# A change to a kernel

A Trainium2 kernel in Tile. Each change is traced through the code before it is run; then its result is given, and at the end why.

## The inputs

From the reference program:

~~~python
kernel_name = 'mk_xattn_seq_d4_seqx_r4_b4bd35'
~~~

The reference program's inputs, by name, type and shape:

~~~text
x: float32 [4, 512, 512]
ctx_2048: float32 [4, 512, 512]
mask_Bx1xSxS2_ff0: float32 [4, 1, 512, 512]
mask_BxS2_ik0: int32 [4, 512]
L0_xattn_Wq: float32 [512, 512]
L0_xattn_bq: float32 [512]
L0_xattn_Wk: float32 [512, 128]
L0_xattn_bk: float32 [128]
L0_xattn_Wv: float32 [512, 128]
L0_xattn_bv: float32 [128]
L0_xattn_Wo: float32 [512, 512]
L0_xattn_bo: float32 [512]
L0_xattn_gamma: float32 [512]
L0_xattn_beta: float32 [512]
L1_xattn_ln1_w: float32 [512]
L1_xattn_ln1_b: float32 [512]
L1_xattn_ln2_w: float32 [512]
L1_xattn_ln2_b: float32 [512]
L1_xattn_maa_x: float32 [512]
L1_xattn_maa_w: float32 [512]
L1_xattn_maa_k: float32 [512]
L1_xattn_maa_v: float32 [512]
L1_xattn_maa_r: float32 [512]
L1_xattn_maa_g: float32 [512]
L1_xattn_maa_w1: float32 [512, 160]
L1_xattn_maa_w2: float32 [5, 32, 512]
L1_xattn_time_decay: float32 [512]
L1_xattn_decay_w1: float32 [512, 64]
L1_xattn_decay_w2: float32 [64, 512]
L1_xattn_faaaa: float32 [32, 16, 1]
L1_xattn_Wr: float32 [512, 512]
L1_xattn_Wk: float32 [512, 512]
L1_xattn_Wv: float32 [512, 512]
L1_xattn_Wg: float32 [512, 512]
L1_xattn_Wo: float32 [512, 512]
L1_xattn_gn_w: float32 [512]
L1_xattn_gn_b: float32 [512]
L1_xattn_fmaa_k: float32 [512]
L1_xattn_fmaa_r: float32 [512]
L1_xattn_fWk: float32 [512, 512]
L1_xattn_fWr: float32 [512, 512]
L1_xattn_fWv: float32 [512, 512]
L2_xattn_ln1_w: float32 [512]
L2_xattn_ln1_b: float32 [512]
L2_xattn_ln2_w: float32 [512]
L2_xattn_ln2_b: float32 [512]
L2_xattn_maa_x: float32 [512]
L2_xattn_maa_w1: float32 [512, 160]
L2_xattn_maa_w2: float32 [5, 32, 512]
L2_xattn_maa_stack: float32 [5, 512]
L2_xattn_time_decay: float32 [512]
L2_xattn_decay_w1: float32 [512, 64]
L2_xattn_decay_w2: float32 [64, 512]
L2_xattn_faaaa: float32 [32, 16]
L2_xattn_Wr: float32 [512, 512]
L2_xattn_Wk: float32 [512, 512]
L2_xattn_Wv: float32 [512, 512]
L2_xattn_Wg: float32 [512, 512]
L2_xattn_Wo: float32 [512, 512]
L2_xattn_gn_w: float32 [512]
L2_xattn_gn_b: float32 [512]
L2_xattn_ffn_maa_k: float32 [512]
L2_xattn_ffn_maa_r: float32 [512]
L2_xattn_ffn_Wk: float32 [512, 512]
L2_xattn_ffn_Wr: float32 [512, 512]
L2_xattn_ffn_Wv: float32 [512, 512]
L3_xattn_q_w: float32 [512, 512]
L3_xattn_q_b: float32 [512]
L3_xattn_kv_w: float32 [512, 1024]
L3_xattn_kv_b: float32 [1024]
L3_xattn_out_w: float32 [512, 512]
L3_xattn_out_b: float32 [512]
L3_xattn_postnorm_w: float32 [512]
L3_xattn_mlp_w1: float32 [512, 2048]
L3_xattn_mlp_b1: float32 [2048]
L3_xattn_mlp_w2: float32 [2048, 512]
L3_xattn_mlp_b2: float32 [512]
~~~

## The kernel

This version passes the check below. Parts that the changes do not touch are left out, as marked.

~~~python
from contextlib import ExitStack
import concourse.bass as bass
import concourse.tile as tile
from concourse import mybir
from concourse._compat import with_exitstack
from concourse.masks import make_identity
F32 = mybir.dt.float32
I32 = mybir.dt.int32
AF = mybir.ActivationFunctionType
ALU = mybir.AluOpType
AX = mybir.AxisListType
PSUM = bass.MemoryType.PSUM
P = 128
B, L, C = 4, 512, 512
KC = C // P
LT = L // P
HS = 16
TS = 256
BUFS = {"mix": 4, "cx": 3}
NW = 4
NVEC = 15
(V_MAAX, V_MAA, V_DECAY, V_LN1W, V_LN1B, V_GNW, V_GNB, V_LN2W, V_LN2B, V_FK, V_FR) = (
# ... lines 23 to 25 left out
def tile_xattn_rwkv_perceiver(ctx: ExitStack, tc: tile.TileContext, t: dict, out: bass.AP):
    nc = tc.nc
    const = ctx.enter_context(tc.tile_pool(name="const", bufs=1))
    xpool = ctx.enter_context(tc.tile_pool(name="xres", bufs=1))
    wpool = ctx.enter_context(tc.tile_pool(name="w", bufs=NW))
    ident = const.tile([P, P], F32, name="ident")
    make_identity(nc, ident)
    mhalf = const.tile([P, TS // 4], F32, name="mhalf")
    nc.gpsimd.memset(mhalf, -0.5)
    def group_mask(n, name):
        g = P // n
        m = const.tile([P, n], F32, name=name)
        nc.gpsimd.memset(m, 1.0)
        nc.gpsimd.affine_select(
            out=m, in_=m, compare_op=ALU.is_ge, fill=0.0, base=0, pattern=[[-g, n]], channel_multiplier=1
        )
        nc.gpsimd.affine_select(
            out=m, in_=m, compare_op=ALU.is_ge, fill=0.0, base=g - 1, pattern=[[g, n]], channel_multiplier=-1
        )
        return m
    mask16 = group_mask(8, "mask16")
    xn = [[xpool.tile([P, C], F32, name=f"x_{b}_{lt}") for lt in range(LT)] for b in range(B)]
    def load_w(src, name):
        w = wpool.tile([P, KC, C], F32, tag="w", name=name)
        nc.sync.dma_start(w, src.rearrange("(k p) n -> p k n", p=P))
        return w
    def row_bcast(pool, src, n, name):
        r = pool.tile([P, n], F32, name=name)
        nc.sync.dma_start(r, src[None, :].to_broadcast([P, n]))
        return r
    def mm(ps, pairs):
        for i, (lhsT, rhs) in enumerate(pairs):
            nc.tensor.matmul(ps, lhsT, rhs, start=(i == 0), stop=(i == len(pairs) - 1))
    def inv_sqrt(pool, var, n, scale, eps, tag):
        r = pool.tile([P, n], F32, tag=tag, name=tag)
        nc.vector.tensor_scalar(r, var, scale, eps, ALU.mult, ALU.add)
        nc.gpsimd.tensor_tensor(r, r, mhalf[:, :n], ALU.pow)
        return r
    def layer_norm(pool, tiles, eps, dst):
        n = len(tiles)
        mv = pool.tile([P, n, 2], F32, tag="ln_mv", name="ln_mv")
        for i, x in enumerate(tiles):
            st = pool.tile([P, 6], F32, tag="ln_st", name="ln_st", bufs=2)
            nc.vector.bn_stats(st, x)
            nc.vector.bn_aggr(mv[:, i, :], st)
        rstd = inv_sqrt(pool, mv[:, :, 1], n, 1.0, eps, "ln_rs")
        for i, x in enumerate(tiles):
            nc.vector.tensor_scalar(dst[i], x, mv[:, i, 0:1], rstd[:, i : i + 1], ALU.subtract, ALU.mult)
    psum = {}
    def psum_tile(shape, name):
        pool, tag = psum["p"]
        return pool.tile(shape, F32, tag=tag, name=name)
    def layer0(ahead, ep):
        NG, NKV, HD = 4, 8, 16
        NR = 4
        with (
            tc.tile_pool(name="l0c", bufs=1) as cp,
            tc.tile_pool(name="l0b", bufs=2) as bp,
            tc.tile_pool(name="l0s", bufs=2) as sp,
            tc.tile_pool(name="l0ps", bufs=7, space=PSUM) as ps_s,
            tc.tile_pool(name="l0po", bufs=1, space=PSUM) as ps_o,
        ):
            wk = cp.tile([P, KC, P], F32, name="wk")
            nc.sync.dma_start(wk, t["L0_Wk"].rearrange("(k p) n -> p k n", p=P))
            bk = cp.tile([P, 1], F32, name="bk")
            nc.sync.dma_start(bk, t["L0_bk"][:, None])
            bq = cp.tile([P, NG], F32, name="bq")
# ... lines 93 to 95 left out
            pm2 = cp.tile([P, 2], F32, name="pm2")
            nc.vector.tensor_reduce(pm2, par, AX.X, ALU.add)
            bkm = cp.tile([P, 2], F32, name="bkm")
            nc.vector.tensor_scalar(bkm, pm2, bk, None, ALU.mult)
            one2 = cp.tile([P, 2], F32, name="one2")
# ... lines 101 to 105 left out
            mxs = cp.tile([P, 2, LT, P], F32, name="mxs")
            nc.gpsimd.memset(mxs, 0.0)
            st = {}
            FIRST, PIECE, TURN, SUMS, LAST = range(5)
            def halves(ps, pairs):
                for i, (lhsT, rhs) in enumerate(pairs):
                    if i == len(pairs) // 2:
                        yield 1, PIECE
                    nc.tensor.matmul(ps, lhsT, rhs, start=(i == 0), stop=(i == len(pairs) - 1))
            def loads(b):
                nonlocal wq, wv, bv
                d = st[b] = {"q": [None] * NG, "nm": [None] * LT, "nmT": [None] * LT, "o2": None}
                cT = d["cT"] = wpool.tile([P, KC, L], F32, tag="w", name="cT")
# ... lines 119 to 122 left out
                xT = d["xT"] = wpool.tile([P, KC, L], F32, tag="w", name="xT")
                nc.sync.dma_start(xT, t["xT"][:, b * L : (b + 1) * L].rearrange("(k p) n -> p k n", p=P))
                if wv is None:
                    wv = cp.tile([P, KC, P], F32, name="wv")
# ... lines 127 to 129 left out
            def mask(b, lt):
                nm = st[b]["nm"][lt] = bp.tile([P, L], F32, tag="nm", name="nm", bufs=5)
                nc.sync.dma_start(nm, t["mask0"][b, 0, lt * P : (lt + 1) * P, :])
            def residual(b):
                nonlocal wo, bo, gamma, beta
                if wo is None:
                    wo = load_w(t["L0_Wo"], "l0_wo")
                    bo = row_bcast(cp, t["L0_bo"], C, "bo")
                    gamma = row_bcast(cp, t["L0_gamma"], C, "gamma")
                    beta = row_bcast(cp, t["L0_beta"], C, "beta")
                for lt in range(LT):
                    nc.sync.dma_start(xn[b][lt], t["x"][b, lt * P : (lt + 1) * P, :])
                st[b]["rows"] = bo, gamma, beta
            def rows_again(b):
                rows = wpool.tile([P, KC, C], F32, tag="w", name="rows")
                for i, n in enumerate(("bo", "gamma", "beta")):
                    nc.sync.dma_start(rows[:, i], t["L0_" + n][None, :].to_broadcast([P, C]))
                st[b]["rows"] = rows[:, 0], rows[:, 1], rows[:, 2]
                st[b]["o3"] = sp.tile([P, LT, KC, P], F32, tag="aT", name="o3s", bufs=5)
            def keys(b):
                d = st[b]
                km = d["km"] = bp.tile([P, 2, L], F32, tag="km", name="km")
                pk = ps_s.tile([P, L], F32, tag="s", name="pk")
                yield from halves(pk, [(wk[:, k, :], d["cT"][:, k, :]) for k in range(KC)])
                for a in range(2):
                    nc.scalar.activation(
                        km[:, a, :], pk, AF.Identity, bias=bkm[:, a : a + 1], scale=pm2[:, a : a + 1]
                    )
            def vals(b):
                d = st[b]
                vp = d["vp"] = bp.tile([P, LT, NKV, 2 * HD], F32, tag="vp", name="vp")
                nc.gpsimd.memset(vp, 0.0)
                nc.gpsimd.memset(vp[:, :, :, HD : HD + 1], 1.0)
                pv = ps_s.tile([P, LT, NKV, HD], F32, tag="s", name="pv")
                for s in range(LT):
# ... lines 165 to 174 left out
            def query(b, g):
                d = st[b]
                q = d["q"][g] = bp.tile([P, L], F32, tag="q", name="q", bufs=3)
                pq = ps_s.tile([P, L], F32, tag="s", name="pq")
                yield from halves(pq, [(wq[:, k, g * P : (g + 1) * P], d["xT"][:, k, :]) for k in range(KC)])
                nc.scalar.activation(q, pq, AF.Identity, bias=bq[:, g : g + 1], scale=0.25)
            def maskT(b, s):
                d = st[b]
                pt = ps_s.tile([P, L], F32, tag="s", name="ptm")
                for lt in range(LT):
                    nc.tensor.transpose(pt[:, lt * P : (lt + 1) * P], d["nm"][lt][:, s * P : (s + 1) * P], ident)
                nmT = d["nmT"][s] = bp.tile([P, L], F32, tag="nmT", name="nmT", bufs=5)
                nc.scalar.copy(nmT, pt)
            def scores(u):
# ... lines 189 to 191 left out
                for r in range(NR):
                    rs = slice(32 * r, 32 * r + 32)
                    psc = ps_s.tile([P, L], F32, tag="s", name="psc")
                    nc.tensor.matmul(
                        psc,
                        d["q"][g][rs, lt * P : (lt + 1) * P],
                        d["km"][rs, a, :],
                        start=True,
                        stop=True,
                        tile_position=(32 * r, 0),
                    )
                    ps.append(psc)
                for r in range(NR):
                    sc = sp.tile([P, L], F32, tag="sc", name="sc", bufs=1)
                    c = 32 * r + HD * (1 - a)
                    nc.vector.tensor_tensor_reduce(
                        sc, ps[r], d["nm"][lt], 1.0, -3.0e38, ALU.add, ALU.max, mxs[:, a, lt, c : c + 1]
                    )
            def lowered(u):
                b, g, a, _ = u
                d = st[b]
                pt = ps_s.tile([P, LT, P], F32, tag="s", name="pmx")
                for lt in range(LT):
                    nc.tensor.transpose(pt[:, lt, :], mxs[:, a, lt, :], ident)
                q2 = d["q2", a] = sp.tile([P, L], F32, tag="q2", name="q2")
                nc.vector.tensor_tensor(q2, d["q"][g], pt.rearrange("p l q -> p (l q)"), ALU.subtract)
            def turned(u, s, aT):
                b, g, a, _ = u
                d = st[b]
                w = sp.tile([P, NR, L], F32, tag="aT", name="aT", bufs=5)
                aT.append(w)
                nmT = d["nmT"][s]
                n = NR if u == units[-1] else 1
                for r in range(NR):
                    rs = slice(32 * r, 32 * r + 32)
                    pst = ps_s.tile([P, L], F32, tag="s", name="pst")
                    nc.tensor.matmul(
                        pst,
                        d["km"][rs, a, s * P : (s + 1) * P],
                        d["q2", a][rs, :],
                        start=True,
                        stop=True,
                        tile_position=(32 * r, 0),
                    )
                    if r < n:
                        nc.vector.tensor_tensor(w[:, r, :], pst, nmT, ALU.add)
                    else:
                        nc.scalar.copy(w[:, r, :], pst)
                if n < NR:
                    nc.gpsimd.tensor_tensor(
                        w[:, n:, :], w[:, n:, :], nmT[:, None, :].to_broadcast([P, NR - n, L]), ALU.add
                    )
            def weights(s, aT):
                w = aT[s].rearrange("p r l -> p (r l)")
                nc.scalar.activation(w, w, AF.Exp)
            def values(u, aT, po, s):
                b, g, a, _ = u
                for r in range(NR):
                    nc.tensor.matmul(
                        po[32 * r : 32 * r + 32, :],
                        st[b]["vp"][:, s, 2 * r + a, :],
                        aT[s][:, r, :],
                        start=(s == 0),
                        stop=(s == LT - 1),
                        tile_position=(0, 32 * r),
                    )
            def outputs(u, po):
                b, g, a, _ = u
                d = st[b]
                o1 = sp.tile([P, L], F32, tag="o1", name="o1")
                nc.scalar.copy(o1, po)
                yield 1, PIECE
                pn = ps_s.tile([P, LT, NR, 2 * HD], F32, tag="s", name="pn")
                for lt in range(LT):
                    nc.tensor.transpose(
                        pn[:, lt].rearrange("p r d -> p (r d)"), o1[:, lt * P : (lt + 1) * P], ident
                    )
                yield 0, LAST
                if d["o2"] is None:
                    d["o2"] = [
                        sp.tile([P, NR, 2, NG, HD], F32, tag="o2", name="o2", bufs=2 * LT) for _ in range(LT)
                    ]
                rs = sp.tile([P, LT, NR], F32, tag="rs", name="rs")
                nc.vector.reciprocal(rs, pn[:, :, :, HD])
                for lt in range(LT):
                    nc.vector.tensor_tensor(
                        d["o2"][lt][:, :, a, g, :],
                        pn[:, lt, :, :HD],
                        rs[:, lt, :, None].to_broadcast([P, NR, HD]),
                        ALU.mult,
                    )
            def finish(b, lt):
                x = xn[b][lt]
                bo, gamma, beta = st[b]["rows"]
                final = b + 1 == B
                nc.gpsimd.tensor_tensor(x, x, bo, ALU.add)
                o2 = st[b]["o2"][lt].rearrange("p r a g d -> p (r a g d)")
                pt = ps_s.tile([P, KC, P], F32, tag="s", name="pt2")
                for k in range(KC):
                    nc.tensor.transpose(pt[:, k, :], o2[:, k * P : (k + 1) * P], ident)
                y = st[b]["o3"][:, lt] if final else sp.tile([P, KC, P], F32, tag="o1", name="o3")
                nc.scalar.copy(y, pt)
                yield (1 + lt if final else 2), PIECE
                pp = ps_s.tile([P, C], F32, tag="s", name="pp")
                pairs = [(y[:, k, :], wo[:, k, :]) for k in range(KC)]
                if final:
                    mm(pp, pairs)
                else:
                    yield from halves(pp, pairs)
                yield 0, LAST
                nc.vector.tensor_tensor(x, pp, x, ALU.add)
                if not final:
                    yield 1, LAST
                mv = ep.tile([P, 2, 2], F32, tag="mv_mix", name="ln_mv")[:, 0]
                s6 = ep.tile([P, 6], F32, tag="ln_st", name="ln_st", bufs=4)
                nc.vector.bn_stats(s6, x)
                nc.vector.bn_aggr(mv, s6)
                rstd = inv_sqrt(ep, mv[:, 1:2], 1, 1.0, 1e-6, "rs_mix")
                yield 1, LAST
                nc.vector.tensor_scalar(x, x, mv[:, 0:1], rstd, ALU.subtract, ALU.mult)
                nc.gpsimd.tensor_tensor(x, x, gamma, ALU.mult)
                nc.gpsimd.tensor_tensor(x, x, beta, ALU.add)
            units = [(b, g, a, lt) for b in range(B) for g in range(NG) for a in range(2) for lt in range(LT)]
            NU = len(units) // B
            todo = {}
            def later(i, ph, f, *args):
                todo.setdefault((i, ph), []).append(lambda: f(*args))
            def spread(i, gen):
                at = next(gen, None)
                if at:
                    later(i + at[0], at[1], spread, i + at[0], gen)
            def piece(i, f, *args):
                later(i, PIECE, lambda: spread(i, f(*args)))
            def values_of(u, aT, s, box):
                if s == 0:
                    box.append(ps_o.tile([P, L], F32, tag="o", name="po"))
                values(u, aT, box[0], s)
            def outputs_of(i, u, box):
                spread(i, outputs(u, box[0]))
            for b in range(B):
                o = b * NU
                ld = loads(b)
                if b == 0:
                    for _ in ld:
                        pass
                    for lt in range(LT):
                        mask(b, lt)
                    for gen in (keys(b), query(b, 0)):
                        for _ in gen:
                            pass
                    piece(0, vals, b)
                    for s in range(LT):
                        later(1 + s, PIECE, maskT, b, s)
                else:
                    later(o - 29, LAST, next, ld)
                    later(o - 16, LAST, next, ld)
                    piece(o - 14, keys, b)
                    piece(o - 10, vals, b)
                    piece(o - 4, query, b, 0)
                    for s in range(LT):
                        later(o - 4 + s, LAST, mask, b, s)
                        later(o + 2 + s, PIECE, maskT, b, s)
                later(o + 2, LAST, residual, b)
                for g in range(1, NG):
                    piece(o + (2, 6, 14)[g - 1], query, b, g)
                for lt in range(LT):
                    n = o + NU + (10 + LT * lt if b + 1 < B else 11)
                    piece(n, finish, b, lt)
            later((B - 1) * NU + 27, LAST, rows_again, B - 1)
            psum["p"] = ps_s, "s"
            next(ahead)
            later(NU + 2, LAST, next, ahead)
            for n in range(6):
                later((B - 1) * NU + (17, 18, 19, 20, 22, 24)[n], PIECE if n in (2, 5) else LAST, next, ahead)
            for i in range(len(units) + 20):
                if i < len(units):
                    u = units[i]
                    scores(u)
                    if u[3] == LT - 1:
# ... lines 371 to 381 left out
    def recurrent(lp, ep):
        NI = 4
        NT = TS // P
        units = [(li, b, hf) for li in (1, 2) for b in range(B) for hf in range(L // TS)]
        orders = {1: "wkvrg", 2: "kwvrg"}
        G = 2 * NI
        TP = TS // 2
        EARLY, SOON, MID, LATE = range(4)
        mp = sp = pvr = pyp = W = A = None
        k32 = group_mask(32, "k32")
        ksel = lp.tile([P, 4, 32], F32, name="ksel")
        nc.vector.tensor_copy(ksel, k32[:, None, :].to_broadcast([P, 4, 32]))
        kself = ksel.rearrange("p a h -> p (a h)")
        g32 = lp.tile([P, 32], F32, name="g32")
        nc.vector.tensor_reduce(g32, ident.rearrange("p (a h) -> p h a", a=4), AX.X, ALU.add)
        gm32 = lp.tile([P, 32], F32, name="gm32")
        nc.vector.tensor_scalar(gm32, g32, 1.0 / HS, None, ALU.mult)
        vsel = lp.tile([P, 32, 4], F32, name="vsel")
        nc.vector.tensor_copy(vsel, g32[:, :, None].to_broadcast([P, 32, 4]))
        vself = vsel.rearrange("p h a -> p (h a)")
        gsel = lp.tile([P, 4, 32], F32, name="gsel")
        nc.vector.tensor_copy(gsel, g32[:, None, :].to_broadcast([P, 4, 32]))
        gself = gsel.rearrange("p a h -> p (a h)")
        gmean = lp.tile([P, P], F32, name="gmean")
        nc.vector.tensor_scalar(gmean, gself, 1.0 / HS, None, ALU.mult)
        rp = lp.tile([P, TS], F32, name="rp")
        nc.gpsimd.memset(rp, 0.0)
        stT = lp.tile([P, KC, B, 2], F32, name="stT")
        nc.sync.dma_start(stT, t["stT"].rearrange("(k p) b r -> p k b r", p=P))
        yield
        small = {}
        def load_small(li):
            n = f"L{li}_"
            d = small[li] = {}
            vec = d["vec"] = lp.tile([P, KC, NVEC], F32, tag="vec", name=n + "vec", bufs=2)
            nc.sync.dma_start(vec, t[n + "vec"].rearrange("(k p) v -> p k v", p=P))
            vk = d["vk"] = lp.tile([P, NI, NVEC], F32, tag="veck", name=n + "veck", bufs=2)
            nc.sync.dma_start(vk, t[n + "vec"].rearrange("(p i) v -> p i v", i=NI))
            u = d["u"] = lp.tile([P, NI], F32, tag="u", name=n + "u", bufs=2)
            nc.sync.dma_start(u, t[n + "u"].rearrange("h (a i) -> (h a) i", i=NI))
            vp = lp.tile([P, NI, NVEC], F32, tag="vecp", name=n + "vecp", bufs=1)
# ... lines 423 to 426 left out
            gn = d["gn"] = lp.tile([P, NI, 2], F32, tag="gnv", name=n + "gn", bufs=2)
            nc.vector.tensor_scalar(gn, vp[:, :, V_GNW : V_GNB + 1], 0.5, None, ALU.mult)
            w1 = d["w1"] = lp.tile([P, KC, 160], F32, tag="w1", name=n + "w1")
            nc.sync.dma_start(w1, t[n + "maa_w1"].rearrange("(k p) n -> p k n", p=P))
            w2 = d["w2"] = lp.tile([P, C], F32, tag="w2", name=n + "w2")
            nc.sync.dma_start(w2, t[n + "maa_w2"][0:4].rearrange("f d c -> (f d) c"))
            dw1 = d["dw1"] = lp.tile([P, KC, 64], F32, tag="dw1", name=n + "dw1")
            nc.sync.dma_start(dw1, t[n + "decay_w1"].rearrange("(k p) n -> p k n", p=P))
            dw2 = d["dw2"] = lp.tile([96, C], F32, tag="dw2", name=n + "dw2")
# ... lines 436 to 439 left out
        def perm(w, i):
            return w.rearrange("p (m i) -> p i m", i=NI)[:, i]
        def flat(a):
            return a.rearrange("p a l -> p (a l)")
        def pairs(a):
            return a.rearrange("p i (m o) -> p i o m", o=2)
        def firsts(a):
            return a[:, :, :TP]
        def seconds(a):
            return a[:, :, TP:]
        def stats(tag, tiles):
            mv = ep.tile([P, NT, 2], F32, tag="mv_" + tag, name="ln_mv")
            for i, x in enumerate(tiles):
                s6 = ep.tile([P, 6], F32, tag="ln_st", name="ln_st", bufs=4)
                nc.vector.bn_stats(s6, x)
                nc.vector.bn_aggr(mv[:, i, :], s6)
            nm = mv[:, :, 0]
            nc.vector.tensor_scalar(nm, nm, -1.0, None, ALU.mult)
            rstd = inv_sqrt(ep, mv[:, :, 1], NT, 1.0, 1e-5, "rs_" + tag)
            nc.gpsimd.tensor_tensor(nm, nm, rstd, ALU.mult)
            return nm, rstd
        def scaled(tag, tiles, nm, rstd):
            if mp:
                z = mp.tile([P, NT, C], F32, tag=tag, name="z", bufs=BUFS[tag])
            else:
                z = wpool.tile([P, 2, NT, C], F32, tag="w", name="z0")[:, 0]
            for i, x in enumerate(tiles):
                nc.scalar.activation(
                    z[:, i], x, AF.Identity, bias=nm[:, i : i + 1], scale=rstd[:, i : i + 1]
                )
            return z
        def turned(z, vec, xa, wi, bi):
            for k in range(0, KC, 2):
                pt = psum_tile([P, 2, NT, P], "ptn")
                for a in range(2):
                    for i in range(NT):
                        nc.tensor.transpose(pt[:, a, i, :], z[:, i, (k + a) * P : (k + a + 1) * P], ident)
                for a in range(2):
                    nc.scalar.activation(
                        xa[:, k + a],
                        pt[:, a].rearrange("p i l -> p (i l)"),
                        AF.Identity,
                        bias=vec[:, k + a, bi : bi + 1],
                        scale=vec[:, k + a, wi : wi + 1],
                    )
        def added(dst, src):
            nc.gpsimd.dma_start(dst, src, accum_op=ALU.add)
        def shift(sx, cur, before):
            nc.gpsimd.tensor_tensor(sx[:, :, 1:], cur[:, :, : TS - 1], cur[:, :, 1:], ALU.subtract)
            nc.gpsimd.tensor_tensor(sx[:, :, 0], before, cur[:, :, 0], ALU.subtract)
        st = {}
        def mixes(q):
            li, b, hf = units[q]
            n = f"L{li}_"
            if li not in small:
# ... lines 495 to 499 left out
            cur = lp.tile([P, KC, TS], F32, tag="xa", name="xa")
# ... lines 501 to 506 left out
            last = d["last"] = ep.tile([P, KC], F32, tag="last", name="last")
            nc.scalar.copy(last, cur[:, :, TS - 1])
            yield -11 if q == 1 else -9, MID
            if mp:
                sx = mp.tile([P, KC, TS], F32, tag="sx", name="sx", bufs=1)
            else:
                both = wpool.tile([P, 2, KC, TS], F32, tag="w", name="sx0")
# ... lines 514 to 516 left out
            if mp:
                mix = mp.tile([P, KC, TS], F32, tag="mix", name="mixx", bufs=BUFS["mix"])
# ... lines 519 to 523 left out
            th = lp.tile([P, 2, TS], F32, tag="th", name="th")
# ... lines 525 to 539 left out
            def second(pair):
                for x in pair:
                    ms[x] = mp.tile([P, KC, TS], F32, tag="mix", name="mix_" + x, bufs=BUFS["mix"])
                for k in range(0, KC, 2):
                    pms = {x: psum_tile([P, 2, TS], "pmm") for x in pair}
                    for a in range(2):
                        for x in pair:
                            f = order.index(x)
                            r, w = (32 * f, c["w2"]) if f < 4 else (64, c["dw2"])
                            nc.tensor.matmul(
                                pms[x][:, a, :],
                                w[r : r + 32, (k + a) * P : (k + a + 1) * P],
                                th[r : r + 32, f // 4, :],
                                start=True,
                                stop=True,
                                tile_position=(r, 0),
                            )
# ... lines 557 to 562 left out
            def mixed(pair):
                for x in pair:
                    nc.vector.tensor_tensor(ms[x], ms[x], sx, ALU.mult)
                    if q:
                        added(ms[x], cur)
                    else:
                        nc.vector.tensor_tensor(ms[x], ms[x], cur, ALU.add)
            def product(x):
                dst = d[x] = mp.tile(full, F32, tag="o_" + x, name="o_" + x, bufs=1 if x == "v" else 2)
# ... lines 572 to 604 left out
            def gated():
                for dst, pm in gates:
                    nc.vector.scalar_tensor_tensor(dst, dst, 1.0, pm, ALU.add, ALU.mult)
# ... lines 608 to 614 left out
            if hf == 0:
                S = d["S"] = sp.tile([P, NI, HS], F32, tag="S", name="S")
# ... lines 617 to 622 left out
            td = sp.tile([64, TS], F32, tag="td", name="td", bufs=1)
# ... lines 624 to 626 left out
            w = d["w"] = mp.tile(full, F32, tag="o_w", name="o_w", bufs=1)
# ... lines 628 to 646 left out
            else:
                ruk = mp.tile(full, F32, tag="mix", name="ruk", bufs=BUFS["mix"])
# ... lines 649 to 652 left out
            if q > 0:
                ruk = mp.tile(full, F32, tag="mix", name="ruk", bufs=BUFS["mix"])
# ... lines 655 to 659 left out
            k, r = d["k"], d["r"]
            nc.gpsimd.tensor_tensor(ruk, ruk, k, ALU.mult)
            rk = mp.tile([P, NI, TP], F32, tag="rk", name="rk", bufs=1)
            nc.vector.tensor_tensor(rk, seconds(r), firsts(k), ALU.mult)
            D = d["D"] = mp.tile([P, NI, TP], F32, tag="D", name="D", bufs=1)
# ... lines 665 to 677 left out
            al = sp.tile([P, TS], F32, tag="al", name="al", bufs=1)
# ... lines 679 to 684 left out
            y = d["y"] = mp.tile(full, F32, tag="y", name="y")
            nc.gpsimd.tensor_tensor(y, d["v"], al[:, None, :].to_broadcast(full), ALU.mult)
            nc.gpsimd.tensor_tensor(seconds(y), seconds(y), rk, ALU.add)
            if q == 0:
                product("g")
# ... lines 690 to 692 left out
        def repeated(q, e):
            vr = vrs[q, e] = pvr.tile([P, 4, 2, TS], F32, tag="vr", name="vr")
            v = st[q]["v"]
            for a in range(4):
                rs = slice(32 * a, 32 * a + 32)
                nc.tensor.matmul(
                    vr[:, a].rearrange("p f l -> p (f l)"),
                    vself[rs],
                    flat(v[rs, 2 * e : 2 * e + 2, :]),
                    start=True,
                    stop=True,
                    tile_position=(32 * a, 0),
                )
        kvs, ys = {}, {}
        def begun(g):
            q, e, i = place(g)
            d = st[q]
            if units[q][2]:
                d["S"] = st[q - 1]["S"]
            kv = kvs[g] = mp.tile([P, 8, TP + 1], F32, tag="kv", name="kv")
# ... lines 713 to 725 left out
        def place(g):
            q, j = divmod(g, G)
            return q, j // NI, j % NI
        def quarters(kv):
            return kv.rearrange("p (q f) l -> p q f l", f=2)
        def states(q):
            return st[q]["S"].rearrange("p i (q e f) -> p i e q f", e=2, f=2)
        def scan(g):
            q, e, i = place(g)
            d = st[q]
            kv = kvs.pop(g)
            nc.vector.tensor_tensor_scan(flat(kv), flat(W[g % 2]), flat(kv), 0.0, ALU.mult, ALU.add)
            if units[q][2] == 0:
                nc.vector.tensor_copy(states(q)[:, i, e], quarters(kv)[:, :, :, TP])
            for h in range(2):
                y = ys[g, h] = mp.tile([P, 4, 2, TP], F32, tag="ry", name="ry", bufs=4)
# ... lines 742 to 747 left out
        def summed(g):
            q, e, i = place(g)
            d = st[q]
            if i == 0:
                d["py"] = pyp.tile([P, 2, TS], F32, tag="y", name="py")
# ... lines 753 to 762 left out
        def taken(g):
            q, e, i = place(g)
            ye = st[q]["y"][:, 2 * e : 2 * e + 2, :]
            nc.vector.tensor_tensor(ye, st[q]["py"], ye, ALU.add)
        def outputs(q):
            li, b, hf = units[q]
            n = f"L{li}_"
            c, d = small[li], st[q]
            y = d["y"]
            NQ = TS // 4
# ... lines 773 to 775 left out
            mean = sp.tile([P, TS], F32, tag="mean", name="mean", bufs=1)
# ... lines 777 to 780 left out
            sq = mp.tile(full, F32, tag="cx", name="sq", bufs=BUFS["cx"])
# ... lines 782 to 795 left out
            rstd = sp.tile([P, NQ], F32, tag="gn_rs", name="gn_rs")
            nc.vector.tensor_scalar(rstd, var, 1.0, 1e-5, ALU.mult, ALU.add)
            yield 11, EARLY
            nc.gpsimd.tensor_tensor(rstd, rstd, mhalf[:, :NQ], ALU.pow)
            yield 12, LATE
            for a in range(4):
                rs = slice(32 * a, 32 * a + 32)
                nc.scalar.copy(rp[rs, NQ * a : NQ * a + NQ], rstd[rs])
            yield 13, EARLY
            pm = psum_tile([P, TS], "pbc")
            mm(pm, [(gself, rp)])
            bc = sp.tile([P, TS], F32, tag="mean", name="bc", bufs=1)
# ... lines 808 to 811 left out
            yg = mp.tile(full, F32, tag="cx", name="yg", bufs=BUFS["cx"])
            for i in range(NI):
# ... lines 814 to 819 left out
                )
            nc.gpsimd.tensor_tensor(yg, yg, d["g"], ALU.mult)
            yield 15, MID
            wo = wpool.tile([P, NI, C], F32, tag="w", name=n + "wo")
# ... lines 824 to 836 left out
        def channels(q):
            li, b, hf = units[q]
            n = f"L{li}_"
            vec, d = small[li]["vec"], st[q]
# ... lines 841 to 845 left out
            cur = mp.tile([P, KC, TS], F32, tag="xc", name="xc", bufs=1)
            turned(z, vec, cur, V_LN2W, V_LN2B)
            last = d["lastc"] = sp.tile([P, KC], F32, tag="lastc", name="lastc")
            nc.scalar.copy(last, cur[:, :, TS - 1])
            yield 22, MID
            sx = mp.tile([P, KC, TS], F32, tag="sxc", name="sxc", bufs=1)
            shift(sx, cur, stT[:, :, b, 0] if hf == 0 else st[q - 1]["lastc"])
            def shifted(name, i):
                dst = mp.tile([P, KC, TS], F32, tag="cx", name=name, bufs=BUFS["cx"])
                for k in range(KC):
                    nc.scalar.activation(dst[:, k], sx[:, k], AF.Copy, scale=vec[:, k, i : i + 1])
                added(dst, cur)
                return dst
            yield 23, EARLY
            xk = shifted("xk", V_FK)
# ... lines 861 to 863 left out
            kk = mp.tile([P, KC, TS], F32, tag="cx", name="kk", bufs=BUFS["cx"])
# ... lines 865 to 900 left out
        def follow(q, at, gen):
            g, ph = at
            steps.setdefault((G * q + g, ph), []).append((q, gen))
        follow(0, at, first)
        for q in range(len(units)):
            if q > 0:
                follow(q, (-13 if q == 1 else -11, LATE), mixes(q))
            follow(q, (9, EARLY), outputs(q))
            follow(q, (19, LATE), channels(q))
        end = G * len(units)
        with (
            tc.tile_pool(name="rm", bufs=2) as mp,
            tc.tile_pool(name="rs", bufs=2) as sp,
            tc.tile_pool(name="rpv", bufs=1, space=PSUM) as pvr,
            tc.tile_pool(name="rpy", bufs=1, space=PSUM) as pyp,
            tc.tile_pool(name="rpp", bufs=3, space=PSUM) as pp,
        ):
            psum["p"] = pp, "p"
            W = [mp.tile([P, 8, TP + 1], F32, tag=f"W{i}", name=f"W{i}", bufs=1) for i in range(2)]
            A = mp.tile([P, 8, TP + 1], F32, tag="A", name="A", bufs=1)
            for z in (*W, A):
                nc.gpsimd.memset(z[:, :, 0:1], 0.0)
            for g in range(at[0], end + 28):
                if 0 < g <= end:
# ... lines 925 to 927 left out
                if 0 <= g < end:
                    scan(g)
                if 0 < g < end - 2 and g % NI == NI - 2:
                    repeated(*place(g + 2)[:2])
                for ph in (EARLY, SOON, MID, LATE):
                    for q, gen in steps.pop((g, ph), ()):
                        at = next(gen, None)
                        if at:
                            follow(q, at, gen)
                    if ph == MID and 0 < g <= end and g % NI == 0:
                        taken(g - 1)
    def layer3():
        NH, HD, N = 16, 32, 2 * L
        NB = N // P
        NR = 4
        T2 = 2 * P
        with (
            tc.tile_pool(name="l3c", bufs=1) as cp,
            tc.tile_pool(name="l3b", bufs=1) as bp,
            tc.tile_pool(name="l3s", bufs=2) as sp,
            tc.tile_pool(name="l3ps", bufs=7, space=PSUM) as ps_s,
            tc.tile_pool(name="l3po", bufs=1, space=PSUM) as ps_o,
        ):
            cols = cp.tile([P, KC, 3], F32, name="cols3")
# ... lines 952 to 954 left out
            ones = cp.tile([P, 32], F32, name="ones")
            nc.gpsimd.memset(ones, 1.0)
            zeros = cp.tile([P, L], F32, name="zeros")
            nc.gpsimd.memset(zeros, 0.0)
            ob = row_bcast(cp, t["L3_ob"], C, "ob")
            b1 = cp.tile([P, 4 * KC], F32, name="b1")
# ... lines 961 to 963 left out
            def begin(b):
                d = st[b]
                cT = d["cT"] = bp.tile([P, KC, L], F32, tag="cT", name="cT")
                nc.sync.dma_start(cT, t["ctxT"][:, b * L : (b + 1) * L].rearrange("(k p) n -> p k n", p=P))
                mi = sp.tile([P, L], I32, tag="sc", name="mi")
                nc.sync.dma_start(mi, t["mask3"][b : b + 1, :].to_broadcast([P, L]))
                nm = bp.tile([P, L], F32, tag="nm", name="nm", bufs=2)
                nc.vector.tensor_scalar(nm, mi, 0.0, 1e30, ALU.is_equal, ALU.mult)
                d["nm"] = nm, zeros
                mci = bp.tile([P, LT], I32, tag="mci", name="mci", bufs=2)
                nc.sync.dma_start(mci, t["mask3"][b].rearrange("(s p) -> p s", p=P))
                mc = d["mc"] = bp.tile([P, LT], F32, tag="mc", name="mc", bufs=2)
                nc.vector.tensor_scalar(mc, mci, 0.0, -1e30, ALU.is_equal, ALU.mult)
                xT = d["xT"] = bp.tile([P, KC, L], F32, tag="xT", name="xT")
                for k in range(KC):
                    pt = ps_s.tile([P, L], F32, tag="s", name="ptx")
                    for i in range(LT):
                        nc.tensor.transpose(pt[:, i * P : (i + 1) * P], xn[b][i][:, k * P : (k + 1) * P], ident)
                    nc.scalar.copy(xT[:, k, :], pt)
                    if k % 2:
                        yield
            def prep(b, m):
                d = st[b]
                ms = slice(m * P, (m + 1) * P)
                w3 = {}
                for x in "qkv":
                    w3[x] = bp.tile([P, KC, P], F32, tag="w3" + x, name="w3" + x)
                    nc.sync.dma_start(w3[x], t["L3_W" + x][:, ms].rearrange("(k p) n -> p k n", p=P))
                q = d["q", m] = bp.tile([P, L], F32, tag="q", name="q", bufs=3)
                pm = ps_s.tile([P, L], F32, tag="s", name="pq")
                mm(pm, [(w3["q"][:, k, :], d["xT"][:, k, :]) for k in range(KC)])
                nc.scalar.activation(q, pm, AF.Identity, bias=cols[:, m, 0:1], scale=-1.0 / HD)
                yield
                kT = d["k", m] = bp.tile([P, 2, L], F32, tag="kT", name="kT", bufs=3)
                v = d["v", m] = bp.tile([P, NB, P], F32, tag="v", name="v", bufs=3)
                for a, src in enumerate((d["cT"], d["xT"])):
                    pm = ps_s.tile([P, L], F32, tag="s", name="pk")
                    mm(pm, [(w3["k"][:, k, :], src[:, k, :]) for k in range(KC)])
                    nc.scalar.activation(kT[:, a, :], pm, AF.Identity, bias=cols[:, m, 1:2])
                    yield
                    pm = ps_s.tile([P, LT, P], F32, tag="s", name="pv")
                    for j in range(LT):
                        mm(pm[:, j, :], [(src[:, k, j * P : (j + 1) * P], w3["v"][:, k, :]) for k in range(KC)])
                    nc.vector.tensor_tensor(
                        v[:, a * LT : (a + 1) * LT, :],
                        pm,
                        vb[:, None, ms].to_broadcast([P, LT, P]),
                        ALU.add,
                    )
                    yield
            def row_scores(lhsT, rhs, name):
                ps = []
                for r in range(NR):
                    rs = slice(32 * r, 32 * r + 32)
                    psc = ps_s.tile([P, L], F32, tag="s", name=name)
                    nc.tensor.matmul(psc, lhsT[rs], rhs[rs], start=True, stop=True, tile_position=(32 * r, 0))
                    ps.append(psc)
                return ps
            def least(u, lt, a):
                b, m = u
                d = st[b]
                if (lt, a) == (0, 0):
                    d["mx", m] = sp.tile([P, 2, LT, NR], F32, tag="mx", name="mx", bufs=2)
                mx = d["mx", m]
                ps = row_scores(d["q", m][:, lt * P : (lt + 1) * P], d["k", m][:, a, :], "psc")
                for r in range(NR):
                    sc = sp.tile([P, L], F32, tag="sc", name="sc", bufs=2)
                    nc.vector.tensor_tensor_reduce(
                        sc,
                        ps[r],
                        d["nm"][a],
                        1.0,
                        mx[:, 0, lt, r : r + 1] if a else 3.0e38,
                        ALU.add,
                        ALU.min,
                        mx[:, a, lt, r : r + 1],
                    )
            def spread(u):
                b, m = u
                d = st[b]
                mb = d["mb"] = sp.tile([P, NR, L], F32, tag="mb", name="mb", bufs=1)
                for r in range(NR):
                    pb = ps_s.tile([P, L], F32, tag="s", name="pb")
                    for lt in range(LT):
                        nc.tensor.transpose(
                            pb[:, lt * P : (lt + 1) * P], d["mx", m][:, 1, lt, r : r + 1].to_broadcast([P, P]), ident
                        )
                    nc.scalar.copy(mb[:, r, :], pb)
            def turned(u, s):
                b, m = u
                d = st[b]
                ps = row_scores(d["k", m][:, s // LT, s % LT * P : (s % LT + 1) * P], d["q", m], "pst")
                w = d["w", s] = sp.tile([P, NR, L], F32, tag="aT", name="aT", bufs=3)
                for r in range(NR):
                    nc.vector.tensor_tensor(w[:, r, :], ps[r], d["mb"][:, r, :], ALU.subtract)
                wf = w.rearrange("p r l -> p (r l)")
                if s < LT:
                    nc.scalar.activation(wf, wf, AF.Exp, bias=d["mc"][:, s : s + 1], scale=-1.0)
                else:
                    nc.scalar.activation(wf, wf, AF.Exp, scale=-1.0)
                if s == 1:
                    acc = d["acc"] = sp.tile([P, NR, L], F32, tag="acc", name="acc", bufs=1)
                    nc.gpsimd.tensor_tensor(acc, d["w", 0], w, ALU.add)
                elif s > 1:
                    nc.gpsimd.tensor_tensor(d["acc"], d["acc"], w, ALU.add)
            def columns(po, lhsT, rhs, **kw):
                for r in range(NR):
                    nc.tensor.matmul(
                        po[32 * r : 32 * r + 32, :], lhsT(r), rhs[:, r, :], tile_position=(0, 32 * r), **kw
                    )
            def values(u, s):
                b, m = u
                d = st[b]
                if s == 0:
                    d["po"] = ps_o.tile([P, L], F32, tag="o", name="po")
                v = d["v", m]
                columns(
                    d["po"], lambda r: v[:, s, 32 * r : 32 * r + 32], d["w", s], start=(s == 0), stop=(s == NB - 1)
                )
                if s == NB - 1:
                    if "y" not in d:
                        d["y"] = bp.tile([P, KC, L], F32, tag="y", name="y")
                    nc.scalar.copy(d["y"][:, m, :], d["po"])
            def divided(u):
                b, m = u
                d = st[b]
                pn = ps_s.tile([P, L], F32, tag="s", name="pn")
                columns(pn, lambda r: ones, d["acc"], start=True, stop=True)
                rs = sp.tile([P, L], F32, tag="sc", name="rs")
                nc.vector.reciprocal(rs, pn)
                y = d["y"][:, m, :]
                nc.vector.tensor_tensor(y, y, rs, ALU.mult)
            def finish(b):
                d = st[b]
                y = d["y"]
                wo = load_w(t["L3_Wo"], "l3_wo")
                nTs, aos = [], []
                for lt in range(LT):
                    pm = ps_s.tile([P, C], F32, tag="s", name="pout")
                    mm(pm, [(y[:, k, lt * P : (lt + 1) * P], wo[:, k, :]) for k in range(KC)])
                    x = xn[b][lt]
                    ao = sp.tile([P, C], F32, tag="ao", name="ao", bufs=4)
                    nc.vector.tensor_tensor(ao, pm, ob, ALU.add)
                    nc.vector.tensor_tensor(ao, ao, x, ALU.add)
                    sq = sp.tile([P, C], F32, tag="sc", name="sq")
                    ss = sp.tile([P, 1], F32, tag="ss", name="ss")
                    nc.scalar.activation(sq, ao, AF.Square, accum_out=ss)
                    rstd = inv_sqrt(sp, ss, 1, 1.0 / C, 1e-6, "rms")
                    nc.vector.tensor_scalar(ao, ao, rstd, None, ALU.mult)
                    nc.gpsimd.tensor_tensor(x, x, b2, ALU.add)
                    aos.append(ao)
                    yield
                for h in range(L // T2):
                    nT = bp.tile([P, KC, T2], F32, tag="nT", name="nT", bufs=2)
                    for k in range(0, KC, 2):
                        pt = ps_s.tile([P, 2, 2, P], F32, tag="s", name="ptn")
                        for e in range(2):
                            for i in range(2):
                                nc.tensor.transpose(
                                    pt[:, e, i, :], aos[2 * h + i][:, (k + e) * P : (k + e + 1) * P], ident
                                )
# ... lines 1125 to 1134 left out
                for h in range(L // T2):
                    nT = nTs[h]
                    for j in range(4):
                        m1 = load_w(t["L3_W1"][:, j * C : (j + 1) * C], f"l3_m1_{j}")
                        hT = bp.tile([P, KC, T2], F32, tag="hT", name="hT", bufs=2)
                        for m in range(0, KC, 2):
                            pm = ps_s.tile([P, 2, T2], F32, tag="s", name="ph")
                            for e in range(2):
                                mm(pm[:, e, :], [(m1[:, k, (m + e) * P : (m + e + 1) * P], nT[:, k, :]) for k in range(KC)])
                            for e in range(2):
                                i = j * KC + m + e
                                nc.scalar.activation(
                                    hT[:, m + e, :], pm[:, e, :], AF.Gelu_apprx_tanh, bias=b1[:, i : i + 1]
                                )
                            yield
                        m2 = load_w(t["L3_W2"][j * C : (j + 1) * C, :], f"l3_m2_{j}")
                        for i in range(2):
                            lt = 2 * h + i
                            pm = ps_s.tile([P, C], F32, tag="s", name="po2")
                            mm(pm, [(hT[:, k, i * P : (i + 1) * P], m2[:, k, :]) for k in range(KC)])
                            nc.vector.tensor_tensor(xn[b][lt], pm, xn[b][lt], ALU.add)
                            if j == 3:
                                nc.sync.dma_start(out[b, lt * P : (lt + 1) * P, :], xn[b][lt])
                            yield
            def chain(*gens):
                for x in gens:
                    yield from x
            def piece(*gens):
                return any(next(x, NB) is None for x in gens)
            units = [(b, m) for b in range(B) for m in range(KC)]
            for _ in chain(begin(0), prep(0, 0)):
                pass
            early = rest = iter(())
            for i in range(NB * (len(units) + 1) + 2):
                n, s = divmod(i, NB)
                u, old = [units[j] if 0 <= j < len(units) else None for j in (n, n - 1)]
                if u and s == 0:
                    for _ in early:
                        pass
                    b, m = u
                    if m + 1 < KC:
                        early = prep(b, m + 1)
                    elif b + 1 < B:
                        early = chain(begin(b + 1), prep(b + 1, 0))
                if i % (NB * KC) == NB + 2 and n // KC > 0:
                    for _ in rest:
                        pass
                    rest = finish(n // KC - 1) if n // KC < B else iter(())
                if u:
                    least(u, s // 2, s % 2)
                piece(early, rest)
                if old:
                    if s == 0:
                        spread(old)
                    if i > 2 * NB and s == 1:
                        divided(units[n - 2])
                    turned(old, s)
                elif i > 2 * NB and s == 1:
                    divided(units[n - 2])
                piece(rest)
                if i > NB:
                    w, ws = divmod(i - 1, NB)
                    if w - 1 < len(units):
                        values(units[w - 1], ws)
            for _ in rest:
                pass
            for _ in finish(B - 1):
                pass
    E = mybir.EngineType
    with (
        tc.manual_schedule(engines={E.PE, E.DVE, E.Activation, E.Pool}),
        tc.tile_pool(name="rl", bufs=1) as lp,
        tc.tile_pool(name="rt", bufs=2) as ep,
    ):
        ahead = recurrent(lp, ep)
        layer0(ahead, ep)
        for _ in ahead:
            pass
    with tc.manual_schedule(engines={E.PE}):
        layer3()
def _layout(a):
    import numpy as np
    o = {}
    x, ctx = a["x"], a["ctx_2048"]
    o["x"], o["ctx"] = x, ctx
    o["xT"] = x.reshape(B * L, C).T
    o["ctxT"] = ctx.reshape(B * L, C).T
    o["stT"] = ctx[:, :2, :].transpose(2, 0, 1)
    o["mask0"] = a["mask_Bx1xSxS2_ff0"]
    o["mask3"] = a["mask_BxS2_ik0"]
    p = "L0_xattn_"
    o["L0_Wq"] = a[p + "Wq"].reshape(C, 8, 4, 16).transpose(0, 2, 1, 3).reshape(C, C)
    o["L0_bq"] = a[p + "bq"].reshape(8, 4, 16).transpose(0, 2, 1).reshape(P, 4)
# ... lines 1228 to 1253 left out
    o["L3_b1"], o["L3_b2"] = a[p + "mlp_b1"].reshape(4 * KC, P).T, a[p + "mlp_b2"]
    return {k: np.ascontiguousarray(v) for k, v in o.items()}
def kernel(**inputs):
    import numpy as np
# ... lines 1258 to 1261 left out
    for name, a in _layout({k: np.asarray(v) for k, v in inputs.items()}).items():
        arrays[f"in_{name}"] = a
        aps[name] = nc.dram_tensor(f"in_{name}", a.shape, mybir.dt.from_np(a.dtype), kind="ExternalInput").ap()
    out = nc.dram_tensor("out", (B, L, C), F32, kind="ExternalOutput").ap()
    with tile.TileContext(nc) as tc:
        tile_xattn_rwkv_perceiver(tc, aps, out)
    r = run_bass_kernel_spmd(nc, [arrays], core_ids=[0])
    return r.results[0]["out"]
~~~

## The check

Each version is built for the chip and then run in the instruction-level simulator with its race detector on. The run must end, and the outputs must be finite and agree with the reference within bounds. A version can fail by a data race, a semaphore race, a deadlock, NaN or inf, wrong values, a read of memory that it has not written, or a refusal by the build. The simulator fills memory that was never written with NaN and refuses most reads of bytes that still belong to an earlier tile. Tile gives a tile its slot at its first write; tiles of one tag take their slots in the order in which the code first writes them, while other ready work may be reordered; a deadlock over slots is found when the kernel is built. The race detector takes semaphore waits and drains, with what follows from them, as order. Queue order serves between TensorE's matmuls and transposes, except in the row-tile case below; on another engine it does not order a compute instruction's write after an earlier compute instruction's read, whatever the distance. It also counts as data races, when nothing orders them, two engines on one PSUM bank and 32-partition quadrant, reads included; two matmuls from different row tiles of one tiling mode into one bank and quadrant; and two Pool instructions in which different Q7 cores both read or both write the same 16 partitions, the cores being counted from each operand's start partition. A wait on an engine's compute instruction covers its earlier compute instructions. Most reads of SBUF or PSUM bytes last written under another tensor's name are refused, padding included.

## Change 1, to the kernel above

~~~diff
--- before.py
+++ after.py
@@ -1062,10 +1062,10 @@
                 else:
                     nc.scalar.activation(wf, wf, AF.Exp, scale=-1.0)
                 if s == 1:
-                    acc = d["acc"] = sp.tile([P, NR, L], F32, tag="acc", name="acc", bufs=1)
+                    acc = d["acc", m] = sp.tile([P, NR, L], F32, tag="acc", name="acc", bufs=1)
                     nc.gpsimd.tensor_tensor(acc, d["w", 0], w, ALU.add)
                 elif s > 1:
-                    nc.gpsimd.tensor_tensor(d["acc"], d["acc"], w, ALU.add)
+                    nc.gpsimd.tensor_tensor(d["acc", m], d["acc", m], w, ALU.add)
             def columns(po, lhsT, rhs, **kw):
                 for r in range(NR):
                     nc.tensor.matmul(
@@ -1084,15 +1084,18 @@
                     if "y" not in d:
                         d["y"] = bp.tile([P, KC, L], F32, tag="y", name="y")
                     nc.scalar.copy(d["y"][:, m, :], d["po"])
+            def counted(u):
+                b, m = u
+                d = st[b]
+                pn = ps_s.tile([P, L], F32, tag="s", name="pn")
+                columns(pn, lambda r: ones, d["acc", m], start=True, stop=True)
+                rs = d["rs", m] = sp.tile([P, L], F32, tag="sc", name="rs")
+                nc.vector.reciprocal(rs, pn)
             def divided(u):
                 b, m = u
                 d = st[b]
-                pn = ps_s.tile([P, L], F32, tag="s", name="pn")
-                columns(pn, lambda r: ones, d["acc"], start=True, stop=True)
-                rs = sp.tile([P, L], F32, tag="sc", name="rs")
-                nc.vector.reciprocal(rs, pn)
                 y = d["y"][:, m, :]
-                nc.vector.tensor_tensor(y, y, rs, ALU.mult)
+                nc.vector.tensor_tensor(y, y, d["rs", m], ALU.mult)
             def finish(b):
                 d = st[b]
                 y = d["y"]
@@ -1162,10 +1165,17 @@
             def piece(*gens):
                 return any(next(x, NB) is None for x in gens)
             units = [(b, m) for b in range(B) for m in range(KC)]
+            NU = NB * len(units)
+            def behind(i):
+                if i < NU - NB * (KC - 1) + 2:
+                    return 38 * ((1 - i) % (NB * KC)) // (NB * KC)
+                return sum(0.75 if j < NU - NB else 1.35 if j < NU else 2 for j in range(i + 1, NU + NB))
+            LAG = 2
             for _ in chain(begin(0), prep(0, 0)):
                 pass
             early = rest = iter(())
-            for i in range(NB * (len(units) + 1) + 2):
+            left = 0
+            for i in range(NU + NB + LAG):
                 n, s = divmod(i, NB)
                 u, old = [units[j] if 0 <= j < len(units) else None for j in (n, n - 1)]
                 if u and s == 0:
@@ -1176,26 +1186,31 @@
                         early = prep(b, m + 1)
                     elif b + 1 < B:
                         early = chain(begin(b + 1), prep(b + 1, 0))
-                if i % (NB * KC) == NB + 2 and n // KC > 0:
+                w, ws = divmod(i - NB - LAG, NB)
+                if u and ws == 0 and w and w % KC == 0:
                     for _ in rest:
                         pass
-                    rest = finish(n // KC - 1) if n // KC < B else iter(())
+                    rest = finish(w // KC - 1)
+                    left = 38
                 if u:
                     least(u, s // 2, s % 2)
-                piece(early, rest)
+                if piece(early):
+                    pass
+                elif piece(rest):
+                    left -= 1
                 if old:
                     if s == 0:
                         spread(old)
-                    if i > 2 * NB and s == 1:
-                        divided(units[n - 2])
+                if ws == NB - 1 and 0 <= w < len(units):
+                    counted(units[w])
+                if old:
                     turned(old, s)
-                elif i > 2 * NB and s == 1:
-                    divided(units[n - 2])
-                piece(rest)
-                if i > NB:
-                    w, ws = divmod(i - 1, NB)
-                    if w - 1 < len(units):
-                        values(units[w - 1], ws)
+                if left > min(34, behind(i)) and piece(rest):
+                    left -= 1
+                if 0 <= w < len(units):
+                    values(units[w], ws)
+                    if ws == NB - 1:
+                        divided(units[w])
             for _ in rest:
                 pass
             for _ in finish(B - 1):
~~~

### Trace

1. Hunks, in order.
- `turned`: `acc` moves from `d["acc"]` to `d["acc", m]`; the tile, tag "acc" and bufs=1 are unchanged.
- `counted` is split out of `divided`. It holds the `pn` PSUM tile (tag "s"), the ones matmul over `acc`, and `rs` (tag "sc", pool default 2 slots), now stored as `d["rs", m]`. `divided` keeps only the multiply on `d["y"][:, m, :]`.
- Driver: `NU`=128, a pacing function `behind`, `LAG`=2, and a counter `left`. The range becomes 128+8+2 = 138 trips, against 138 before.
- Loop: `finish` starts on `w, ws`. `piece(early)` comes first, then `piece(rest)`. `counted` sits before `turned`, the second `piece(rest)` is gated, `values` lags by two steps, and `divided` follows the last `values`.

2. Trip arithmetic. `turned` at trip i handles global step j = i-8. `w, ws = divmod(i - NB - LAG, NB)` gives `values` step i-10 = j-2, where it was j-1 before. The first trip with work is i=10 (w=0, ws=0). For i<10, w is negative and `0 <= w` blocks both uses. At the last trip, i=137, i-10=127 gives w=15, ws=7, so unit 15 gets `counted`, its last `values` and `divided`. All 128 steps are covered.

3. Do three slots of tag "aT" still suffice? `w = d["w", s] = sp.tile(..., tag="aT", name="aT", bufs=3)`. Step j is first written at trip j+8 and read by `values` at trip j+10. Step j takes the slot of j-3, whose `values` ran at trip (j-3)+10 = j+7, one trip earlier on PE. The Pool readers of j-3 also belong to earlier trips; step 0 is last read by Pool at s=1. Live at once are j, j-1 and j-2: exactly three. The dictionary key `("w", s)` is overwritten only eight steps later, so `values` two steps behind still finds its own tile. This holds with no slot to spare.

4. `acc` has one slot. Unit w finishes accumulating at s=7, trip 8w+15. `counted(units[w])` runs at i = 8w+17, where i%8=1 and the `turned` unit is w+1 at s=1. That call allocates the next `acc`. In the code `counted` stands before `turned(old, s)`, so the PE read of the old tile is issued before the new first write and before any PE work depending on that write. For unit 0: `counted` at i=17, then `turned((0,1), 1)` at i=17. For unit 15: i=137, where `old` is None, so nothing follows. The slot passes on in code order.

5. `rs` is now live longer: is tag "sc" exhausted between write and read? After `nc.vector.reciprocal(rs, pn)` come `turned` (no "sc" tile), at most one `piece(rest)` and `values`, then `nc.vector.tensor_tensor(y, y, d["rs", m], ALU.mult)` in the same trip. A `finish` step up to its first four yields allocates one `sq` of "sc", so two slots suffice even then. The next `least` allocates after `divided`. The key uses the same m in both calls of one trip, so the read tile is the one just written.

6. `v` has bufs=3 and is now read one trip later. `prep` for unit u begins at i=8(u-1), and `v` is first written in its third piece, at i=8(u-1)+2. The slot belonged to unit u-3, whose last `values` is at 8(u-3)+17 = 8(u-1)+1. That is one trip earlier, so the PE reads precede the allocation. A new batch uses `chain(begin, prep)`, which adds two pieces and shifts the write later still. `kT` and `q` are read by `least` and `turned` only, and those trips did not move. The early generator advances at the same trips as before, because `any` stopped after `early` yielded there too.

7. `po` has one bank. Its new tile is written at `values(u, 0)`, i=8w+10; the previous unit's copy `nc.scalar.copy(d["y"][:, m, :], d["po"])` is issued at 8w+9. That copy must never wait for PE work lying behind the next `po`, or PE would stick. The copy for m=0 of a new batch needs the single `y` slot, released when `finish` of the old batch has done its four `pout` groups. Do those four steps come in time?

8. First case: `finish(0)` starts at w=4, ws=0, i=42, with `left = 38`. Unit 3's `divided` ran at i=41, so `y` is complete. The new `y` is first written at unit 4, s=7, i=49. `early` = `prep(1,2)` yields at i=40..44. The gate: behind(42)=38*23//32=27 and 38>27, so a step; behind(43)=26, a step; behind(44)=24 (38*21//32), a step; i=45 gives one step from the ungated branch and one from the gate (23). Five steps by i=45, so all four `pout` groups precede i=49. The case at i=74 has the same residues and the same numbers.

9. Last case: `finish(2)` starts at i=106, and the new `y` comes at i=113. 106 is not below 128-24+2=106, so the sum applies: 13*0.75+8*1.35+8*2=36.55, capped to 34. i=106: 38>34, a step, left 37. i=107: a step, 36. i=108: a step, 35. i=109: `early` is exhausted, a step, 34; then 34>34 is false. Four steps by i=109, before 113. The cap of 34 secures this.

10. Is any generator lost? At a new start `for _ in rest: pass` drains the old one. At the end `for _ in rest` precedes `finish(B - 1)`, which comes after `divided(units[15])` at i=137. For w=16 the loop never reaches ws=0 (i=138). At i=2, w=-1 and -1%4=3, so no false start; at i=10, w=0 is falsy. Before i=42 `left` is 0 and `behind` is never negative, so the gate stays shut over the empty iterator. `left` only steers timing; a miscount could not drop a step.

11. PSUM pressure: `counted` takes one "s" bank of seven and is released by the reciprocal, whose output needs only an "sc" slot from earlier DVE or ACT work. `turned` then takes four, released by DVE subtracts that wait on `values` of j-3, already earlier on PE. No reader of a bank waits on later PE work. `pn` has four column tiles, each in its own quadrant of one bank, all on row 0; `po` is a different bank. The Trainium skill's PSUM page makes `first_mm` clear only the quadrants written, so the four `start=True` writes do not disturb each other.

12. Operands: `reciprocal` reads PSUM on VectorE and writes SBUF; the multiply is SBUF only; Pool touches only `acc` and `w` in SBUF, with all operands on the same partitions. No shape or pool size grew. The arithmetic is the same, and `y` for m is copied by ScalarE before `divided` names it. The left-out parts of `finish` were unchanged and only its yield count matters, bounded by the drain.

13. Weighing: the riskiest access is the reuse of the single `y` slot against `finish`, which would deadlock if fewer than four steps ran in time. It is closed by `left > min(34, behind(i))`, which gives four steps by i=109 and five by i=45. The tight "aT" and `v` rings each close with one trip to spare. The forecast is that the version will pass.

Verdict before the run: it passes the check (chance of passing: 92 in 100).

### Result

The version passed the check. It also gave the right result on a Trainium2 chip.

## Why change 1 passed

A near version deadlocked:

~~~text
DeadlockException: Deadlock detected!
Tile l3_m2_1_23559 (needed by I-23560, InstDMACopy from kernel.py::50) is waiting for a slot of tag 'w' of pool 'w' (bufs=4); all of that tag's slots are held by l3_m1_0_23320, l3_m1_1_23474, l3_m2_0_23401, l3_wo_22794.
Tile y_23057 (needed by I-23058, InstTensorCopy from kernel.py::1086) is waiting for a slot of tag 'y' (without tag= or offset=, a tile's tag is its name) of pool 'l3b' (bufs=1); all of that tag's slots are held by y_21192.
Tile po_23109 (needed by I-23110, InstMatmult from kernel.py::1071) is waiting for a slot of tag 'o' of pool 'l3po' (bufs=1); all of that tag's slots are held by po_22679.
[cut]
~~~

From that version to this one:

~~~diff
--- before.py
+++ after.py
@@ -1167,4 +1167,8 @@
             units = [(b, m) for b in range(B) for m in range(KC)]
             NU = NB * len(units)
+            def behind(i):
+                if i < NU - NB * (KC - 1) + 2:
+                    return 38 * ((1 - i) % (NB * KC)) // (NB * KC)
+                return sum(0.75 if j < NU - NB else 1.35 if j < NU else 2 for j in range(i + 1, NU + NB))
             LAG = 2
             for _ in chain(begin(0), prep(0, 0)):
@@ -1202,7 +1206,6 @@
                 if old:
                     turned(old, s)
-                if left and (n < len(units) - KC or left > 2 * (NU + NB - i) - (NU - i) // 2):
-                    if piece(rest):
-                        left -= 1
+                if left > min(34, behind(i)) and piece(rest):
+                    left -= 1
                 if 0 <= w < len(units):
                     values(units[w], ws)
~~~

The place most open to breaking is the single "y" slot of pool "l3b". `nc.scalar.copy(d["y"][:, m, :], d["po"])` for m=0 of the last batch stands at i=113. It needs the previous `y` free, so all four `pout` groups of `finish(2)`, begun at i=106, must come before PE reaches the next `po` at i=114. PE follows code order, as the manual schedule asks.

`if left > min(34, behind(i)) and piece(rest):` gives that. At 106, 107 and 108 the cap is 34 and `left` is 38, 37, 36, so three steps run. At 109 `early` is exhausted and the ungated branch makes the fourth.

The near version's gate is `left > 2 * (NU + NB - i) - (NU - i) // 2`, for n=13 at i=106. It demands more than 49 there, so it is shut. Steps come only at 109, 110 and 111. `prep(3, 3)` then occupies 112 to 116, and the gate stays shut through 115 (35 against 40, 39, 37 and 36). The fourth group comes only at 116, behind the next `po` at 114.

The message shows this: `y_23057` waits on `y_21192`, and `po_23109` on `po_22679`, whose copy needs `y_23057`. That `y_21192` is batch 2's tile is likely; the message gives no batch. The rule comes from the code and the message.

The trace in hindsight. The forecast was right. Steps 7 to 9 decided it: the need for four `finish` steps, and their count. Recounted, five steps come by i=45 against the write at i=49, the case at 74 repeats the residues, and four come by i=109 against 113. The near version's three steps confirm that this was the live risk. One sentence is false: step 9's "The cap of 34 secures this." Uncapped, `behind` is 36.55, 35.8 and 35.05 at 106, 107 and 108, still below `left` at 38, 37 and 36, so the same four steps would run by 109 without the cap. The pass settles the doubts over three "aT" slots, the longer life of `rs`, the `v` ring and the single `acc`. Step 12 touches left-out lines of `finish`, but the first four yields, which decide, are printed.

To carry over. When a change re-paces a background generator under a manual PE order, count its steps, trip by trip, up to the first write of the single-slot tile that its early steps release, and do it for the last batch, where the pacing formula differs.
